# A change to a kernel

A Trainium2 kernel in raw Bass. Each change is traced through the code before it is run; then its result is given, and at the end why.

## The inputs

From the reference program:

~~~python
kernel_name = 'mk_recurrent_d1_jaxref_r4_cfdb0b'
_drawn_inputs = setup_inputs
def setup_inputs(seed: int=0):
    np.random.seed(seed)
    _w = jnp.asarray
    def _L0_attn_setup():
        import jax, jax.numpy as jnp
        import numpy as np
        B, T, D, H = (4, 512, 256, 16)
        HD = D // H
        def l2_norm(x, eps=1e-12):
            return x / jnp.maximum(jnp.linalg.norm(x, axis=-1, keepdims=True), eps)
        key = jax.random.key(seed)
        ks = jax.random.split(key, 11)
        std = 0.02
        w = lambda k, shape: jax.random.normal(k, shape, jnp.float32) * std
        return dict(x=jax.random.normal(ks[0], (B, T, D), jnp.float32), Wq=w(ks[1], (D, D)), Wk=w(ks[2], (D, D)), Wv=w(ks[3], (D, D)), Wgamma=w(ks[4], (D, H)), Wf1=w(ks[5], (D, HD)), Wf2=w(ks[6], (HD, D)), Wog1=w(ks[7], (D, HD)), Wog2=w(ks[8], (HD, D)), norm_w=jnp.ones((D,), jnp.float32), Wo=w(ks[9], (D, D)))
    _L0_attn_in = _L0_attn_setup()
    def _L0_ffn_setup():
        import jax, jax.numpy as jnp
        import numpy as np
        B, S, D = (2, 512, 256)
        E, K, DFF = (8, 2, 4 * 256)
        EPS_GATE = 1e-08
        EPS_LN = 1e-05
        key = jax.random.key(seed)
        ks = jax.random.split(key, 4)
        scaled = lambda k, shape, fan: jax.random.normal(k, shape, jnp.float32) / np.sqrt(fan).astype(np.float32)
        return {'x': jax.random.normal(ks[0], (B, S, D), jnp.float32), 'Wg': scaled(ks[1], (D, E), D), 'bg': jnp.zeros((E,), jnp.float32), 'W1': scaled(ks[2], (E, D, DFF), D), 'b1': jnp.zeros((E, DFF), jnp.float32), 'W2': scaled(ks[3], (E, DFF, D), DFF), 'b2': jnp.zeros((E, D), jnp.float32), 'gamma': jnp.ones((D,), jnp.float32), 'beta': jnp.zeros((D,), jnp.float32)}
    _L0_ffn_in = _L0_ffn_setup()
    _d = {'L0_attn_x': _L0_attn_in['x'], 'L0_attn_Wq': _L0_attn_in['Wq'], 'L0_attn_Wk': _L0_attn_in['Wk'], 'L0_attn_Wv': _L0_attn_in['Wv'], 'L0_attn_Wgamma': _L0_attn_in['Wgamma'], 'L0_attn_Wf1': _L0_attn_in['Wf1'], 'L0_attn_Wf2': _L0_attn_in['Wf2'], 'L0_attn_Wog1': _L0_attn_in['Wog1'], 'L0_attn_Wog2': _L0_attn_in['Wog2'], 'L0_attn_norm_w': _L0_attn_in['norm_w'], 'L0_attn_Wo': _L0_attn_in['Wo'], 'L0_ffn_Wg': _L0_ffn_in['Wg'], 'L0_ffn_bg': _L0_ffn_in['bg'], 'L0_ffn_W1': _L0_ffn_in['W1'], 'L0_ffn_b1': _L0_ffn_in['b1'], 'L0_ffn_W2': _L0_ffn_in['W2'], 'L0_ffn_b2': _L0_ffn_in['b2'], 'L0_ffn_gamma': _L0_ffn_in['gamma'], 'L0_ffn_beta': _L0_ffn_in['beta']}
    _x0 = _d['L0_attn_x']
    _d['L0_attn_x'] = jax.random.normal(jax.random.fold_in(jax.random.key(seed), 1), (8, 512, 256), dtype=_x0.dtype)
    del _x0
    return _d
def setup_inputs(seed=0):
    import zlib
    import numpy as np
    out = dict(_drawn_inputs(seed))
    spreads = {'L0_attn_norm_w': (1.0, 0.2),
     'L0_ffn_bg': (0.0, 0.1),
     'L0_ffn_b1': (0.0, 0.365),
     'L0_ffn_b2': (0.0, 0.1),
     'L0_ffn_gamma': (1.0, 0.2),
     'L0_ffn_beta': (0.0, 0.404)}
    factors = {'L0_attn_Wgamma': 8.0,
     'L0_attn_Wf1': 8.0,
     'L0_attn_Wf2': 8.0,
     'L0_attn_Wog1': 8.0,
     'L0_attn_Wog2': 8.0}
    for name, (base, spread) in spreads.items():
        noise = np.random.default_rng([zlib.crc32(name.encode()), seed]).standard_normal(out[name].shape)
        drawn = base * np.exp(spread * noise) if base else spread * noise
        out[name] = jnp.asarray(drawn.astype(out[name].dtype))
    for name, factor in factors.items():
        out[name] = (out[name] * factor).astype(out[name].dtype)
    return out
~~~

## The kernel

This version passes the check below. Parts that the changes do not touch are left out, as marked.

~~~python
from contextlib import ExitStack
import concourse.bass as bass
from concourse import mybir
F32 = mybir.dt.float32
ALU = mybir.AluOpType
ACT = mybir.ActivationFunctionType
AX = mybir.AxisListType
P = 128
B, T, D = 8, 512, 256
H, HD = 16, 16
E, DFF = 8, 1024
KC = D // P
FC = DFF // P
NT = B * T // P
# ... lines 15 to 17 left out
MT = 256
MH = MT // P
NM = (2 * B * T - E) // MT + E
RING = 16
NP = RING // 2
NCH = T // RING
ROW = HD + 1
CHAIN = 9
EPS = 1e-5
ZR = 3
ZP = P
ZN = NM * MT // (ZP * ZR)
RS = 4
OB = 6
SL = 4
FR = 16
# ... lines 34 to 39 stand in the diff
GM = 4
YR = 3
SR = 4
RB = 3
GATED = 3
SHARED = 7
LAND0, LAND_STEP = 390.0, 15.9
PAIR_STEP = 3.83
def build(nc, x, wq, wk, wv, wgamma, wf1, wf2, wog1, wog2, norm_w, wo,
          wg, bg, w1, b1, w2, b2, gamma, beta, out):
    ctx = ExitStack()
    with ctx:
# ... lines 52 to 55 left out
        def sem(name):
            return ctx.enter_context(nc.semaphore(name))
        rec_d = nc.dram_tensor("rec_d", [NCH, RING, B, H, REC], F32, kind="Internal").ap()
# ... lines 59 to 61 left out
        x_acc = sb("x_acc", [P, NT, XW])
        ident = sb("ident", [P, P])
        tri = sb("tri", [P, P])
        ones = sb("ones", [P, P])
# ... lines 66 to 70 left out
        wo_sb = sb("wo_sb", [P, KC, D])
# ... lines 72 to 81 left out
        stats = sb("stats", [P, NT, 6])
        nmean = sb("nmean", [P, NT])
        var = sb("var", [P, NT])
        rstd = sb("rstd", [P, NT])
        shift = sb("shift", [P, NT])
        lt = sb("lt", [P, 3, 8])
        neghalf = sb("neghalf", [P, NT])
# ... lines 89 to 93 left out
        xTs = [xT2[:, n, :, :] for n in range(2)]
        t1 = [sb(f"t1_{n}", [2 * HD, P]) for n in range(2)]
        work = sb("work", [P, 32 * D])
# ... lines 97 to 129 left out
        gT = sb("gT", [P, 2, KC, 2 * P])
        o4 = YR * 2 * GM * D
        yab = wts[:, 0:o4].rearrange("p (r c g d) -> p r c g d", r=YR, c=2, g=GM)
        yn = wts[:, o4:o4 + 2 * GM * D].rearrange("p (u d) -> p u d", u=2 * GM)
        rbh = sb("rbh", [P, RB, RING, REC])
        state = sb("state", [P, SR, HD, HD])
        prod_a = sb("prod_a", [P, NP, 3, HD, ROW])
# ... lines 137 to 139 left out
        cross = sb("cross", [P, 2, NP, HD])
        pair = sb("pair", [P, 2, NP])
        obh = sb("obh", [P, OB, RING, HD])
        psA = [ps(f"psA{n}", [P, 512]) for n in range(2)]
        psB = [ps(f"psB{n}", [P, 512]) for n in range(2)]
# ... lines 145 to 159 stand in the diff
        s_pool0 = sem("s_pool0")
        s_id = sem("s_id")
        s_st = sem("s_st")
# ... lines 163 to 208 left out
        s_hb = sem("s_hb")
        s_y = sem("s_y")
        s_ys = sem("s_ys")
# ... lines 212 to 218 left out
        s_yl = [sem(f"s_yl{n}") for n in range(YR)]
        s_yab = sem("s_yab")
# ... lines 221 to 223 left out
        s_g2 = sem("s_g2")
        s_rb = [sem(f"s_rb{n}") for n in range(RB)]
# ... lines 226 to 232 left out
        s_og = sem("s_og")
        s_od = [sem(f"s_od{n}") for n in range(OB)]
        s_fl = [sem(f"s_fl{n}") for n in range(SL)]
# ... lines 236 to 244 stand in the diff
        s_sgm = sem("s_sgm")
        s_xl = [sem(f"s_xl{n}") for n in range(SL)]
        s_res = sem("s_res")
        s_out = [sem(f"s_out{n}") for n in range(SL)]
# ... lines 249 to 255 left out
        xs_v = xs_d.rearrange("(t s p) d -> t p s d", s=MH, p=P)
        y_v = y_d[0:2 * NT * P, :].rearrange("(c g n p) d -> c g p n d", c=2, n=GM, p=P)
# ... lines 258 to 269 left out
        def prepared(c):
            return 8 * min(c + 1, SHARED + 1) + (c >= SHARED) + 3 * max(0, c - SHARED)
        def shared(g):
            return g // NP >= SHARED
# ... lines 274 to 279 stand in the diff
            n, u = g % NP, g // NP % RB
            wide = [P, 2, HD, HD]
            rows = rbh[:, u, 2 * n:2 * n + 2, :].rearrange("p j c -> p (j c)")[:, F_:2 * REC - F_ + 2 * A_]
# ... lines 283 to 285 left out
        def read_left(eng, g):
            n, u = (g - 1) % NP, (g - 1) // NP % RB
            eng.tensor_tensor(prod_q[:, g % SR, 0, :, 0:HD], state[:, g % SR, :, :],
                              over_v(rbh[:, u, 2 * n + 1, Q_:Q_ + HD]), ALU.mult).then_inc(s_q, 1)
        def read_found(eng, g):
            n, u = g % NP, g // NP % RB
            eng.tensor_tensor(prod_q[:, g % SR, 1, :, 0:HD], state[:, g % SR, :, :],
                              over_v(rbh[:, u, 2 * n, Q_:Q_ + HD]), ALU.mult).then_inc(s_q, 1)
        def read_both(eng, g):
            n, u = g % NP, g // NP % RB
# ... lines 296 to 300 left out
        def _(sp):
            def load_x(g):
                for n in range(*STATS[g]):
                    sp.dma_start(x_acc[:, n, 0:D], x_v[n]).then_inc(s_x[g], 16)
# ... lines 305 to 309 left out
            for w, lo, hi in ((wv, 0, D), (wgamma, D, D + H), (wg, D + H, D + H + E)):
                sp.dma_start(w_vgg[:, :, lo:hi], w.rearrange("(c p) n -> p c n", p=P)).then_inc(s_w, 16)
# ... lines 312 to 317 left out
            sp.dma_start(wo_sb[:, :, :], wo.rearrange("(c p) n -> p c n", p=P)).then_inc(s_c, 16)
# ... lines 319 to 337 left out
            def next_chunk(c):
                sp.wait_ge(s_og, c + 1)
                sp.wait_ge(s_recd[(c + RB) % RS], 16 * ((c + RB) // RS + 1))
# ... lines 341 to 356 left out
            for u in range(2):
                sp.wait_ge(s_yd[u], 16 * MH * ((NM + 1 - u) // 2))
            def fetch(n):
                sp.wait_ge(s_od[n % OB], 16 * (n // OB + 1))
                if n >= FR:
                    sp.wait_ge(s_oT, n - FR + 1)
                if n >= SL:
                    sp.wait_ge(s_fb, n - SL + 1)
                sp.dma_start(f_on[:, n % FR, :], o_r[n]).then_inc(s_fl[n % SL], 16)
            def fetch_x(n):
                if n >= SL:
                    sp.wait_ge(s_out[n % SL], 16 * (n // SL))
                sp.dma_start(fx[:, n % SL, :], x_v[n]).then_inc(s_xl[n % SL], 16)
            def store(n):
                sp.wait_ge(s_res, n + 1)
# ... lines 372 to 395 stand in the diff
        @block.gpsimd
        def _(pool):
            pool.memset(w_up[:, :], 0.0).then_inc(s_pool0, 1)
            pool.memset(zero[:, :], 0.0).then_inc(s_pool0, 1)
            pool.iota(x_acc[:, :, D + 1], [[P, NT]], base=0, channel_multiplier=1,
# ... lines 401 to 404 left out
            pool.memset(ident[:, :], 0.0).then_inc(s_id, 1)
            pool.memset(tri[:, :], 1.0).then_inc(s_id, 1)
            pool.memset(ones[:, :], 1.0).then_inc(s_id, 1)
            pool.memset(neghalf[:, :], -0.5).then_inc(s_id, 1)
# ... lines 409 to 416 left out
            def scales(g):
                lo, hi = STATS[g]
                pool.wait_ge(s_var, g + 1)
                pool.tensor_tensor(rstd[:, lo:hi], var[:, lo:hi], neghalf[:, lo:hi], ALU.pow).then_inc(s_pr, 1)
                pool.wait_ge(s_pr, g + 1)
                pool.tensor_tensor(shift[:, lo:hi], nmean[:, lo:hi], rstd[:, lo:hi], ALU.mult).then_inc(s_rstd, hi - lo)
            def factors(n, u, first, last):
# ... lines 424 to 432 left out
                pool.tensor_tensor(rinv[:, u, :], ssm[:, u, :], neghalf[:, 0:H], ALU.pow).then_inc(s_ng, 1)
# ... lines 434 to 446 left out
            def scatter(n, c):
                pool.indirect_dma_start(xs_d, bass.IndirectOffsetOnAxis(idx[:, 2 * n + c:2 * n + c + 1], 0),
                                        x_acc[:, n, :], None).then_inc(s_sc, 16)
# ... lines 450 to 452 left out
            pool.tensor_copy(x_acc[:, :, D], gs[:, 4, :]).then_inc(s_idx, 1)
            pool.tensor_scalar(x_acc[:, :, D + 1], x_acc[:, :, D + 1], float(NT * P), None, ALU.add).then_inc(s_idx, 1)
# ... lines 455 to 458 left out
            def number(t):
                v = t % 2
                pool.wait_ge(s_xg[v], 16 * (t // 2 + 1))
                if t >= 2:
                    pool.wait_ge(s_yd[v], 16 * MH * (t // 2))
                pool.tensor_copy(ids[:, v, :], xg[v][:, :, D + 1]).then_inc(s_ids, 1)
            def land(t, q):
                v = t % 2
                pool.wait_ge(s_ids, t + 1)
                if t >= 1:
                    pool.wait_ge(s_yd[1 - v], 16 * MH * ((t + 1) // 2))
                if t >= 2:
                    pool.wait_ge(s_yd[v], 16 * MH * (t // 2))
                pool.wait_ge(s_ys, t * MH + (q + 3))
                pool.indirect_dma_start(y_d, bass.IndirectOffsetOnAxis(ids[:, v, q:q + 1], 0),
                                        ysb[v][:, q, :], None).then_inc(s_yd[v], 16)
            def spreads(j):
                lo, hi = 2 * j, 2 * j + 2
                pool.wait_ge(s_sq, hi)
                pool.tensor_scalar(ysq[:, lo:hi], ysq[:, lo:hi], 1.0 / D, EPS, ALU.mult, ALU.add).then_inc(s_yp, 1)
                pool.wait_ge(s_yp, 2 * j + 1)
                pool.tensor_tensor(yrs[:, lo:hi], ysq[:, lo:hi], neghalf[:, lo:hi], ALU.pow).then_inc(s_yp, 1)
                pool.wait_ge(s_yp, 2 * j + 2)
                pool.wait_ge(s_ynm, j + 1)
                pool.tensor_tensor(ysh[:, lo:hi], ynm[:, lo:hi], yrs[:, lo:hi], ALU.mult).then_inc(s_yr, 1)
            def products(g):
                c, n = g // NP, g % NP
                pool.wait_ge(s_chain, g * CHAIN + 1)
                if n == 0 and c == SHARED:
                    pool.wait_ge(s_prep, prepared(c))
                if n == 0 and c > SHARED:
                    pool.wait_ge(s_pp, 3 * (c - SHARED))
# ... lines 491 to 494 left out
                    read_found(pool, g)
                else:
                    read_both(pool, g)
# ... lines 498 to 506 stand in the diff
                pool.tensor_tensor(fx[:, n % SL, :], fx[:, n % SL, :], f_sg[:, n % SL, :], ALU.add).then_inc(s_res, 1)
            def prepare_part(c, part):
                u, done = c % RB, 3 * (c - SHARED - 1)
                rows = rbh[:, u, :, :].rearrange("p (n j) c -> p n (j c)", j=2)
                wide = [P, NP, 2, HD]
# ... lines 512 to 515 left out
                if part == 0:
                    pool.wait_ge(s_rb[u], c // RB * 16 + 16)
# ... lines 518 to 522 left out
                    pool.wait_ge(s_pp, done + 2)
                    pool.tensor_tensor(fk, fk, both(REC + F_), ALU.mult).then_inc(s_pp, 1)
            number(0)
            landed = 0
# ... lines 527 to 556 stand in the diff
        @block.scalar
        def _(act):
            def normal(n):
                act.wait_ge(s_rstd, n + 1)
                act.activation(x_acc[:, n, 0:D], x_acc[:, n, 0:D], ACT.Identity, bias=shift[:, bass.ds(n, 1)],
                               scale=rstd[:, bass.ds(n, 1)]).then_inc(s_xn, 1)
            def turned(n, u, first):
# ... lines 564 to 567 left out
                act.activation(xTs[u][:, :, :], psT[u][:, 0:D].rearrange("p (c t) -> p c t", c=KC), ACT.Copy)\
# ... lines 569 to 571 left out
            def silus(n, u4, first, last):
# ... lines 573 to 579 left out
                act.activation(t1[u][:, :], psT[u][0:2 * HD, D:D + P], ACT.Copy).then_inc(s_t1, 1)
# ... lines 581 to 585 left out
                act.activation(sg[:, u, :], psA[u][:, :], ACT.Sigmoid).then_inc(s_sg, 1)
# ... lines 587 to 591 left out
                act.activation(gam[:, u, :], psB[u][:, D:D + H], ACT.Sigmoid).then_inc(s_gam, 1)
                act.activation(rec[:, u4, :, V_:V_ + HD], heads(psB[u][:, 0:D]), ACT.Copy).then_inc(s_v, 1)
# ... lines 594 to 609 left out
            act.activation(b1_sb[:, :], psT[0][:, 0:E * FC], ACT.Copy).then_inc(s_b1, 1)
            act.wait_ge(s_c, 16 * N_C)
            act.activation(wo_sb[:, 0, :], wo_sb[:, 0, :], ACT.Copy, scale=nw[:, 0:1]).then_inc(s_hb, 4)
            act.activation(wo_sb[:, 1, :], wo_sb[:, 1, :], ACT.Copy, scale=nw[:, 1:2]).then_inc(s_ys, 2)
# ... lines 614 to 626 left out
            def turn_rows(t, v):
                act.wait_ge(s_xgT, t + 1)
                act.activation(xgT[:, :, :], psT[0][:, :].rearrange("p (c t) -> p c t", c=KC), ACT.Copy).then_inc(s_xgs, 1)
            def expert_tile(t, v, first, last):
                e = act.value_load(etab[0:1, bass.ds(t, 1)], min_val=0, max_val=E - 1)
                for m in range(FC):
                    act.wait_ge(s_h, t * (FC // 2) + (m // 2 + 1))
                    act.activation(hT[:, m, :], psA[m // 2 % 2][:, m % 2 * MT:(m % 2 + 1) * MT], ACT.Gelu,
                                   bias=b1_sb[:, bass.ds(e * FC + m, 1)]).then_inc(s_hb, 1)
# ... lines 636 to 640 left out
                for q in range(MH):
                    act.wait_ge(s_y, t * MH + (q + 1))
                    if not first:
                        act.wait_ge(s_yd[v], (t // 2) * (16 * MH))
                    act.activation(ysb[v][:, q, :], psF[q][:, 0:D], ACT.Copy, scale=xg[v][:, q, D:D + 1]).then_inc(s_ys, 1)
                if last == 0:
                    load_w2(later, v)
                if last == 0:
                    act.wait_ge(s_ys, t * MH + (MH + 2))
# ... lines 650 to 666 left out
            for u in range(2):
                act.wait_ge(s_yd[u], 16 * MH * ((NM + 1 - u) // 2))
            def load_y(g):
                for c in range(2):
                    act.dma_start(yab[:, g % YR, c, :, :], y_v[c, g]).then_inc(s_yl[g % YR], 16)
            def summed(n):
                return sums[n // 2 % 2][:, n % 2 * D:(n % 2 + 1) * D]
            def moments(j):
                lo, hi = 2 * j, 2 * j + 2
                act.wait_ge(s_yab, j + 1)
                for n in range(lo, hi):
                    if j > 0:
                        act.wait_ge(s_sq, n - 1)
                    act.activation(junk[:, n % 2, :], summed(n), ACT.Copy, accum_out=ysum[:, n:n + 1]).then_inc(s_sum, 1)
                act.wait_ge(s_sum, hi)
                act.activation(ynm[:, lo:hi], ysum[:, lo:hi], ACT.Copy, scale=-1.0 / D).then_inc(s_ynm, 1)
                act.wait_ge(s_ynm, j + 1)
                for n in range(lo, hi):
                    act.activation(junk[:, n % 2, :], summed(n), ACT.Square, bias=ynm[:, n:n + 1],
                                   accum_out=ysq[:, n:n + 1]).then_inc(s_sq, 1)
            def normed(j):
                act.wait_ge(s_yr, j + 1)
                for n in range(2 * j, 2 * j + 2):
                    if j >= GM:
                        act.wait_ge(s_yT, j - GM + 1)
                    act.activation(yn[:, n % (2 * GM), :], summed(n), ACT.Identity, bias=ysh[:, n:n + 1],
                                   scale=yrs[:, n:n + 1]).then_inc(s_yn, 1)
            def silu_g(j):
                act.wait_ge(s_yT, j + 1)
                if j >= 2:
                    act.wait_ge(s_gB, j - 1)
                for c in range(KC):
                    act.activation(gT[:, j % 2, c, :], psT[0][:, c * 2 * P:(c + 1) * 2 * P], ACT.Silu,
# ... lines 700 to 736 stand in the diff
                pe.wait_ge(s_xn, n + 1)
                if not first:
                    pe.wait_ge(s_t1, n - 1)
                for c in range(KC):
                    mm = pe.transpose(psT[u][:, c * P:(c + 1) * P], x_acc[:, n, c * P:(c + 1) * P], ident[:, :])
                mm.then_inc(s_T, 1)
            def project(n, u, first, last):
# ... lines 744 to 746 left out
                for c in range(KC):
                    mm = pe.matmul(psT[u][0:2 * HD, D:D + P], w_low[:, c, :], xTs[u][:, c, :],
                                   start=(c == 0), stop=(c == KC - 1))
                mm.then_inc(s_L, 1)
                if not first:
                    pe.wait_ge(s_kq, n - 1)
                for c in range(KC):
                    mm = pe.matmul(psA[u][:, :], xTs[u][:, c, :], w_kq[:, c, :], start=(c == 0), stop=(c == KC - 1))
                mm.then_inc(s_A, 1)
# ... lines 756 to 758 left out
                for c in range(KC):
                    mm = pe.matmul(psB[u][:, 0:D + H + E], xTs[u][:, c, :], w_vgg[:, c, :],
                                   start=(c == 0), stop=(c == KC - 1))
                mm.then_inc(s_Bp, 1)
# ... lines 763 to 772 left out
            pe.transpose(psT[0][:, 0:E * FC], b1_rows[:, :], ident[0:E * FC, 0:E * FC]).then_inc(s_b1t, 1)
            pe.wait_ge(s_kq, NT)
            pe.wait_ge(s_lg, NT)
            pe.wait_ge(s_sel, 1)
# ... lines 777 to 782 stand in the diff
                for c in range(KC):
                    for q in range(MH):
                        mm = pe.transpose(psT[0][:, c * MT + q * P:c * MT + (q + 1) * P],
                                          xg[v][:, q, c * P:(c + 1) * P], ident[:, :])
                mm.then_inc(s_xgT, 1)
            def expert_tile(t, v, nth, last):
# ... lines 789 to 791 left out
                for m in range(FC):
                    if m % 2 == 0:
                        pe.wait_ge(s_hb, t * FC + (m + 2))
                    for c in range(KC):
                        mm = pe.matmul(psA[m // 2 % 2][:, m % 2 * MT:(m % 2 + 1) * MT], w1_sb[v][:, c, m * P:(m + 1) * P],
                                       xgT[:, c, :], start=(c == 0), stop=(c == KC - 1))
                    if m % 2 == 1:
                        mm.then_inc(s_h, 1)
# ... lines 800 to 802 left out
                for q in range(MH):
                    pe.wait_ge(s_ys, t * MH + (q + 1))
                    for m in range(FC):
                        if q == 0:
                            pe.wait_ge(s_hb, t * FC + (m + 5))
                        pe.matmul(psF[q][:, 0:D], hT[:, m, q * P:(q + 1) * P], w2_sb[v][:, m, :],
                                  start=(m == 0), stop=False)
                    pe.matmul(psF[q][:, 0:D], ones[0:1, :], b2_flat[:, bass.ds(e * D, D)], start=False, stop=True)\
                        .then_inc(s_y, 1)
            turn_rows(0, 0, 0)
            with pe.Fori(0, (NM - 1) // 2) as tp:
                for v in range(2):
                    expert_tile(tp * 2 + v, v, tp, False)
            expert_tile(NM - 1, 0, (NM - 1) // 2, True)
            def add_experts(j):
                g = j // 2
                pe.wait_ge(s_yl[g % YR], 32 * (g // YR + 1))
                if j >= 2:
                    pe.wait_ge(s_yn, 2 * (j - 1))
                for n in range(2 * j, 2 * j + 2):
                    for c in range(2):
                        mm = pe.matmul(sums[j % 2][:, n % 2 * D:(n % 2 + 1) * D], ident[:, :], yab[:, g % YR, c, n % GM, :],
                                       start=(c == 0), stop=(c == 1))
# ... lines 826 to 833 stand in the diff
                    for n in range(2 * j, 2 * j + 2):
                        mm = pe.transpose(psT[0][:, (2 * c + n % 2) * P:(2 * c + n % 2 + 1) * P],
                                          yn[:, n % (2 * GM), c * P:(c + 1) * P], ident[:, :])
                mm.then_inc(s_yT, 1)
            def turn_back(j):
                pe.wait_ge(s_gT, KC * (j + 1))
                if j > 0:
                    pe.wait_ge(s_g2, 2 * j)
                for n in range(2):
                    for c in range(KC):
# ... lines 844 to 874 stand in the diff
                st = stats[:, lo:hi, :]
                n = hi - lo
                me, mo, ve, vo = st[:, :, 1], st[:, :, 4], st[:, :, 2], st[:, :, 5]
                dve.tensor_tensor(lt[:, 1, 0:n], me, mo, ALU.subtract).then_inc(count, 1)
                dve.tensor_tensor(lt[:, 0, 0:n], me, mo, ALU.add).then_inc(count, 1)
                dve.tensor_tensor(lt[:, 2, 0:n], ve, vo, ALU.add).then_inc(count, 1)
                dve.wait_ge(count, at + 1)
                dve.scalar_tensor_tensor(out=lt[:, 1, 0:n], in0=lt[:, 1, 0:n], scalar=D / 4.0, in1=lt[:, 1, 0:n],
                                         op0=ALU.mult, op1=ALU.mult).then_inc(count, 1)
                dve.wait_ge(count, at + 2)
                dve.tensor_scalar(nmean[:, lo:hi], lt[:, 0, 0:n], -0.5, None, ALU.mult).then_inc(count, 1)
                dve.wait_ge(count, at + 4)
                dve.tensor_tensor(lt[:, 2, 0:n], lt[:, 2, 0:n], lt[:, 1, 0:n], ALU.add).then_inc(count, 1)
                dve.wait_ge(count, at + 6)
            def in_stats(g):
                lo, hi = STATS[g]
                dve.wait_ge(s_x[g], 16 * (hi - lo))
                for n in range(lo, hi):
                    dve.bn_stats(stats[:, n, :], x_acc[:, n, 0:D]).then_inc(s_st, 1)
                dve.wait_ge(s_st, hi)
                spread(lo, hi, s_stc, 6 * g)
                dve.tensor_scalar(var[:, lo:hi], lt[:, 2, 0:hi - lo], 1.0 / D, EPS, ALU.mult, ALU.add).then_inc(s_var, 1)
# ... lines 897 to 907 left out
            def square_sums(n):
                u = n % 2
                dve.wait_ge(s_v, n + 1)
                dve.tensor_tensor(logits[:, n, :], psB[u][:, D + H:D + H + E], bg_bc[:, :], ALU.add).then_inc(s_lg, 1)
# ... lines 912 to 914 left out
                dve.tensor_reduce(ss[:, u, :], heads(ksq), AX.X, ALU.add).then_inc(s_ss, 1)
# ... lines 916 to 926 left out
            def route():
# ... lines 928 to 940 left out
                dve.tensor_tensor(ex, logits[:, :, :], over_e(0), ALU.subtract).then_inc(s_gt, 1)
# ... lines 942 to 955 left out
                dve.tensor_tensor(sel.rearrange("p (t e) -> p t e", e=E), m1, m2, ALU.add).then_inc(s_sel, 1)
# ... lines 957 to 961 left out
                dve.tensor_tensor(x_acc[:, :, D], gs[:, 2, :], gs[:, 0, :], ALU.mult).then_inc(s_gate1, 1)
# ... lines 963 to 970 left out
                link(dve.tensor_tensor(nte[:, 2, :], nte[:, 1, :], nte[:, 0, :], ALU.subtract))
                link(dve.tensor_scalar(nte[:, 2, :], nte[:, 2, :], float(MT), None, ALU.mult))
                link(dve.tensor_tensor(cum[:, :, :], cum[:, :, :], tot[:, :, :], ALU.subtract))
                link(dve.tensor_tensor(cum[:, :, :], cum[:, :, :], psT[0][:, 0:NT * E].rearrange("p (t e) -> p t e", e=E), ALU.add))
                link(dve.tensor_tensor(cum[:, :, :], cum[:, :, :], nte[:, 2, :].unsqueeze(1).broadcast_to(wide), ALU.add))
                for c, mask in enumerate((m1, m2)):
                    link(dve.tensor_tensor(mask, mask, cum[:, :, :], ALU.mult))
                    link(dve.tensor_reduce(slot[:, :, c], mask, AX.X, ALU.add))
                across = [P, NM, E - 1]
                link(dve.tensor_tensor(cmpt[:, :, :], tidx[:, :].unsqueeze(2).broadcast_to(across),
                                       nte[:, 1, 0:E - 1].unsqueeze(1).broadcast_to(across), ALU.is_ge))
                link(dve.tensor_reduce(etab_f[:, :], cmpt[:, :, :], AX.X, ALU.add))
                dve.tensor_copy(etab[:, :], etab_f[:, :]).then_inc(s_slot, 2)
            def out_stats(n):
                dve.wait_ge(s_fl[n % SL], 16 * (n // SL + 1))
# ... lines 986 to 1000 stand in the diff
                k1, q1 = tok[:, :, 0, K_:K_ + HD], tok[:, :, 0, Q_:Q_ + HD]
                first = prepared(c - 1)
                dve.tensor_tensor(cross[:, 1, :, :], a2, k1, ALU.mult).then_inc(s_prep, 1)
# ... lines 1004 to 1009 left out
                dve.tensor_reduce(pair[:, :, :], cross[:, :, :, :], AX.X, ALU.add).then_inc(s_prep, 1)
                dve.wait_ge(s_prep, first + 6)
                dve.tensor_tensor(f1, f1, f2_, ALU.mult).then_inc(s_prep, 1)
                if c >= SHARED:
                    dve.tensor_copy(home_a, a1).then_inc(s_prep, 1)
                dve.wait_ge(s_prep, prepared(c))
            def prepared_rows(c, u):
                dve.wait_ge(s_pp, 3 * (c - SHARED))
                dve.wait_ge(s_chain, c * NP * CHAIN)
                tok = rbh[:, u, :, :].rearrange("p (n j) c -> p n j c", j=2)
                dve.tensor_copy(prod_a[:, :, 0:3:2, :, HD], tok[:, :, :, V_:V_ + HD]).then_inc(s_prep, 1)
                dve.tensor_copy(home_a, tok[:, :, 0, A_:A_ + HD]).then_inc(s_prep, 1)
                dve.tensor_reduce(pair[:, :, :], cross[:, :, :, :], AX.X, ALU.add).then_inc(s_prep, 1)
# ... lines 1023 to 1025 left out
            def sum_row(g, side):
                row = 2 * g - 1 + side
                c = row // RING
                dve.wait_ge(s_q, min(2 * g + 1, T))
                dve.wait_ge(s_chain, min(g + 1, T // 2) * CHAIN)
                if row % RING == 0 and c >= OB:
                    dve.wait_ge(s_od[c % OB], c // OB * 16)
                dve.tensor_reduce(obh[:, c % OB, row % RING, :], prod_q[:, g % SR, side, :, :], AX.X, ALU.add).then_inc(s_o, 1)
            def two_steps(g, tile=None):
# ... lines 1035 to 1047 left out
                dve.tensor_reduce(ubuf[:, par, :, :], prod_a[:, n, 0:3:2, :, :], AX.X, ALU.add).then_inc(s_chain, 1)
# ... lines 1049 to 1065 left out
                dve.tensor_tensor(decayed, decayed, outer[:, 0, :, :], ALU.add).then_inc(s_chain, 1)
# ... lines 1067 to 1071 left out
                dve.tensor_tensor(new, decayed, outer[:, 1, :, :], ALU.add).then_inc(s_chain, 2)
                if g > 1:
                    sum_row(g - 2, 1)
            def two_shared_steps(g, out_tile=None):
                n, u, par = g % NP, g // NP % RB, g % 2
                old, new = state[:, g % SR, :, :], state[:, (g + 1) % SR, :, :]
                u1, u2, raw = home_u[:, par, 0, :], home_u[:, par, 1, :], ubuf[:, par, 1, :]
                done = g * CHAIN + 1
                dve.wait_ge(s_chain, done)
                dve.tensor_tensor(prod_a[:, n, 0, :, 0:HD], old, over_v(home_a[:, n, :]), ALU.mult).then_inc(s_chain, 1)
                sum_row(g - 2, 0)
                dve.wait_ge(s_chain, done + 1)
                dve.tensor_reduce(u1, prod_a[:, n, 0, :, :], AX.X, ALU.add).then_inc(s_chain, 1)
                sum_row(g - 2, 1)
                dve.wait_ge(s_chain, done + 2)
                dve.tensor_tensor(home_o, over_v(rbh[:, u, 2 * n, K_:K_ + HD]), over_k(u1), ALU.mult).then_inc(s_chain, 1)
                dve.wait_ge(s_dec, g + 1)
                dve.tensor_reduce(raw, prod_a[:, n, 2, :, :], AX.X, ALU.add).then_inc(s_chain, 1)
                dve.tensor_scalar(prod_q[:, g % SR, 1, :, HD], u1, pair[:, 0, n:n + 1], None, ALU.mult).then_inc(s_chain, 1)
                dve.wait_ge(s_chain, done + 4)
                dve.scalar_tensor_tensor(out=u2, in0=u1, scalar=pair[:, 1, n:n + 1], in1=raw, op0=ALU.mult, op1=ALU.add)\
                    .then_inc(s_chain, 1)
                dve.wait_ge(s_chain, done + 3)
                dve.tensor_tensor(home_o, prod_a[:, n, 1, :, 0:HD], home_o, ALU.add).then_inc(s_chain, 1)
                dve.wait_ge(s_chain, done + 6)
                dve.tensor_tensor(outer[:, 1, :, :], over_v(rbh[:, u, 2 * n + 1, K_:K_ + HD]), over_k(u2), ALU.mult)\
                    .then_inc(s_chain, 1)
                if out_tile is not None and out_tile < NT - 1:
# ... lines 1100 to 1112 stand in the diff
                if c <= SHARED:
                    prepare(c, u)
                else:
                    prepared_rows(c, u)
                for n in range(NP):
                    if slots is not None and slots + n == NT + 1:
                        route()
                    if n == GATED and 0 < c <= SHARED:
# ... lines 1121 to 1127 stand in the diff
            in_stats(1)
            dve.wait_ge(s_w, 16 * N_W)
            for n in range(HEAD):
                silu(n)
# ... lines 1132 to 1134 left out
                if n + 1 < HEAD:
                    scale_k(n)
                    scale_a(n)
            for r in range(SR):
                dve.memset(prod_q[:, r, 0, :, HD], 0.0).then_inc(s_pad, 1)
# ... lines 1140 to 1146 stand in the diff
                for side in range(2):
                    sum_row(g, side)
# ... lines 1149 to 1155 stand in the diff
            gated(NT - 1)
_INS = ['L0_attn_x', 'L0_attn_Wq', 'L0_attn_Wk', 'L0_attn_Wv', 'L0_attn_Wgamma', 'L0_attn_Wf1', 'L0_attn_Wf2',
        'L0_attn_Wog1', 'L0_attn_Wog2', 'L0_attn_norm_w', 'L0_attn_Wo', 'L0_ffn_Wg', 'L0_ffn_bg', 'L0_ffn_W1',
        'L0_ffn_b1', 'L0_ffn_W2', 'L0_ffn_b2', 'L0_ffn_gamma', 'L0_ffn_beta']
_OUTS = [((B, T, D), 'float32')]
# ... lines 1161 to 1178 left out
~~~

## The check

Each version is built for the chip and then run in the instruction-level simulator with its race detector on. The run must end, and the outputs must be finite and agree with the reference within bounds. A version can fail by a data race, a semaphore race, a deadlock, NaN or inf, wrong values, a read of memory that it has not written, or a refusal by the build. The simulator fills memory that was never written with NaN and refuses most reads of bytes that still belong to an earlier tile.

## Change 1, to the kernel above

~~~diff
--- before.py
+++ after.py
@@ -34,6 +34,8 @@
 XW = D + 2
 HEAD = 4
 WOVEN = NCH - 4
+FIRST = WOVEN * NP - 3
+OUTS = T // 2 - FIRST
 LAG = 5
 STATS = ((0, 4), (4, 8), (8, 16), (16, 24), (24, 32))
 NORMS = tuple((q, q + 4) for q in range(0, NT - 4, 4)) + ((NT - 4, NT - 1), (NT - 1, NT))
@@ -145,15 +147,16 @@
         psF = [ps(f"psF{n}", [P, 512]) for n in range(2)]
         psT = [ps(f"psT{n}", [P, 512]) for n in range(2)]
         sums = [psF[0], psF[1]]
-        home_a = psT[1][:, 0:NP * HD].rearrange("p (n k) -> p n k", n=NP)
         home_u = psB[1][:, 0:4 * HD].rearrange("p (r j v) -> p r j v", r=2, j=2)
         home_o = psB[1][:, 4 * HD:4 * HD + HD * HD].rearrange("p (v k) -> p v k", v=HD)
-        oTs = xTs
+        home_a = psB[1][:, 4 * HD + HD * HD:4 * HD + HD * HD + NP * HD].rearrange("p (n k) -> p n k", n=NP)
         sel = gw[:, 0, :, :].rearrange("p t e -> p (t e)")
         b2_flat = b2_sb[:, :, :].rearrange("a e n -> a (e n)")
         f_on = work[:, 0:FR * D].rearrange("p (u d) -> p u d", u=FR)
         fx, f_sg = (work[:, (FR + n * SL) * D:(FR + (n + 1) * SL) * D].rearrange("p (u d) -> p u d", u=SL)
                     for n in range(2))
+        o5 = (FR + 2 * SL) * D
+        oTs = work[:, o5:o5 + 4 * D].rearrange("p (u h c t) -> p u h c t", u=2, h=2, c=KC)
         s_x = [sem(f"s_x{n}") for n in range(len(STATS))]
         s_w = sem("s_w")
         s_c = sem("s_c")
@@ -236,9 +239,9 @@
         s_fb = sem("s_fb")
         s_fs = sem("s_fs")
         s_fv = sem("s_fv")
-        s_fp = sem("s_fp")
         s_fr = sem("s_fr")
-        s_on = sem("s_on")
+        s_ws = sem("s_ws")
+        s_wc = sem("s_wc")
         s_oT = sem("s_oT")
         s_oTs = sem("s_oTs")
         s_s = sem("s_s")
@@ -274,6 +277,8 @@
         def gate_outputs(eng, c):
             eng.tensor_tensor(obh[:, c % OB, :, :], obh[:, c % OB, :, :], rbh[:, c % RB, :, O_:O_ + HD], ALU.mult)\
                 .then_inc(s_og, 1)
+        def projected(n):
+            return psA[n % 2][:, n // 2 % 2 * D:(n // 2 % 2 + 1) * D]
         def over_v(row):
             return row.unsqueeze(1).broadcast_to([P, HD, HD])
         def decay_and_read(eng, g):
@@ -372,24 +377,24 @@
                 sp.dma_start(out_v[n], fx[:, n % SL, :]).then_inc(s_out[n % SL], 16)
             for n in range(2):
                 fetch(n)
-            for s in range((NCH - WOVEN) * NP):
+            for s in range(OUTS):
                 if s + 2 < NT - 1:
                     fetch(s + 2)
                 if s >= LAG + 1:
                     store(s - LAG - 1)
-                if s + 2 >= LAG:
+                if LAG <= s + 2 < NT + LAG:
                     fetch_x(s + 2 - LAG)
-                if s % NP == GATED:
-                    c = WOVEN + s // NP - 1
+                if (FIRST + s) % NP == GATED:
+                    c = (FIRST + s) // NP - 1
                     sp.wait_ge(s_og, c + 1)
                     if c + RB < NCH:
                         load_chunk(c + RB, c % RB)
                     store_chunk(c)
             store_chunk(NCH - 1)
             fetch(NT - 1)
-            for n in range((NCH - WOVEN) * NP - LAG - 1, NT):
+            for n in range(OUTS - LAG - 1, NT):
                 store(n)
-                if n + 3 < NT:
+                if OUTS + 2 - LAG <= n + 3 < NT:
                     fetch_x(n + 3)
             for u in range(SL):
                 sp.wait_ge(s_out[u], 16 * (NT // SL))
@@ -498,9 +503,7 @@
             def out_scales(q):
                 lo, hi = NORMS[q]
                 pool.wait_ge(s_fv, q + 1)
-                pool.tensor_tensor(rstd[:, lo:hi], var[:, lo:hi], neghalf[:, lo:hi], ALU.pow).then_inc(s_fp, 1)
-                pool.wait_ge(s_fp, q + 1)
-                pool.tensor_tensor(shift[:, lo:hi], nmean[:, lo:hi], rstd[:, lo:hi], ALU.mult).then_inc(s_fr, hi - lo)
+                pool.tensor_tensor(rstd[:, lo:hi], var[:, lo:hi], neghalf[:, lo:hi], ALU.pow).then_inc(s_fr, hi - lo)
             def sum_up(n):
                 pool.wait_ge(s_xl[n % SL], 16 * (n // SL + 1))
                 pool.wait_ge(s_sgm, n + 1)
@@ -527,30 +530,30 @@
             for g in range(SHARED * NP, T // 2):
                 products(g)
                 ready = LAND0 + landed // MH * LAND_STEP
-                if landed < NM * MH and (g - SHARED * NP) * PAIR_STEP + LAND0 >= ready or g >= WOVEN * NP - 1:
+                if landed < NM * MH and (g - SHARED * NP) * PAIR_STEP + LAND0 >= ready or g >= FIRST - 1:
                     while landed < NM * MH:
                         t, q = divmod(landed, MH)
                         land(t, q)
                         if q == 0 and t + 1 < NM:
                             number(t + 1)
                         landed += 1
-                        if g < WOVEN * NP - 1:
+                        if g < FIRST - 1:
                             break
                 if g % NP == GATED and g // NP > SHARED:
                     pool.wait_ge(s_o, g // NP * RING)
                     gate_outputs(pool, g // NP - 1)
                 if 4 <= g % NP < 7 and g // NP + 1 < NCH:
                     prepare_part(g // NP + 1, g % NP - 4)
-                s = g - WOVEN * NP
+                s = g - FIRST
                 if s >= 0:
                     for q, (lo, hi) in enumerate(NORMS):
                         if s == hi:
                             out_scales(q)
                     if s > LAG:
                         sum_up(s - LAG - 1)
-                    if s % 2 == 0:
+                    if s % 2 == 0 and s < NT:
                         spreads(s // 2)
-            for n in range((NCH - WOVEN) * NP - LAG - 1, NT):
+            for n in range(OUTS - LAG - 1, NT):
                 if n == NT - 1:
                     out_scales(len(NORMS) - 1)
                 sum_up(n)
@@ -700,37 +703,33 @@
                                    bias=gb[:, 1, c:c + 1], scale=gb[:, 0, c:c + 1]).then_inc(s_gT, 1)
             def turned_back(j):
                 act.wait_ge(s_gB, j + 1)
-                act.activation(x_acc[:, 2 * j:2 * j + 2, 0:D], psB[0][:, :].rearrange("p (n d) -> p n d", n=2), ACT.Copy)\
-                    .then_inc(s_g2, 2)
-            def out_normed(n):
-                act.wait_ge(s_fr, n + 1)
-                act.activation(f_on[:, n % FR, :], f_on[:, n % FR, :], ACT.Identity, bias=shift[:, n:n + 1],
-                               scale=rstd[:, n:n + 1]).then_inc(s_on, 1)
-            def out_turned(n):
-                act.wait_ge(s_oT, n + 1)
-                if n >= 2:
-                    act.wait_ge(s_s, n - 1)
-                act.activation(oTs[n % 2][:, :, :], psT[0][:, 0:D].rearrange("p (c t) -> p c t", c=KC), ACT.Copy)\
-                    .then_inc(s_oTs, 1)
+                act.activation(x_acc[:, 2 * j:2 * j + 2, 0:D], psB[0][:, :].rearrange("p (n d) -> p n d", n=2), ACT.Copy,
+                               scale=float(D) ** 0.5).then_inc(s_g2, 2)
+            def out_turned(lo, hi):
+                k = lo // 2
+                act.wait_ge(s_oT, hi)
+                if k >= 2:
+                    act.wait_ge(s_s, 2 * k - 2)
+                act.activation(oTs[:, k % 2, lo % 2:lo % 2 + hi - lo, :, :],
+                               psT[1][:, lo % 2 * D:(lo % 2 + hi - lo) * D].rearrange("p (h c t) -> p h c t", c=KC, t=P),
+                               ACT.Copy).then_inc(s_oTs, hi - lo)
             for g in range(YR):
                 load_y(g)
             moments(0)
             for j in range(NT // 2):
                 normed(j)
-                if j % 2 == 1 and j // 2 + YR < NT // GM:
-                    act.wait_ge(s_yab, j + 1)
-                    load_y(j // 2 + YR)
+                if j > 0:
+                    out_turned(2 * j - 2, 2 * j)
+                    turned_back(j - 1)
                 if j + 1 < NT // 2:
                     moments(j + 1)
+                if j % 2 == 0 and j // 2 + YR < NT // GM:
+                    act.wait_ge(s_yab, j + 2)
+                    load_y(j // 2 + YR)
                 silu_g(j)
-                if j > 0:
-                    for n in (2 * j - 2, 2 * j - 1):
-                        out_normed(n)
-                        out_turned(n)
-                turned_back(j)
+            turned_back(NT // 2 - 1)
             for n in range(NT - 2, NT):
-                out_normed(n)
-                out_turned(n)
+                out_turned(n, n + 1)
         @block.tensor
         def _(pe):
             def turn(n, u, first):
@@ -777,6 +776,11 @@
             pe.wait_ge(s_b1, 1)
             pe.matmul(psT[0][:, 0:NT * E], tri[:, :], sel, start=True, stop=True).then_inc(s_cnt, 1)
             pe.matmul(psT[1][:, 0:NT * E], ones[:, :], sel, start=True, stop=True).then_inc(s_cnt, 1)
+            pe.wait_ge(s_hb, 4)
+            pe.wait_ge(s_ys, 2)
+            for c in range(KC):
+                mm = pe.matmul(psB[0][:, 0:D], ones[:, :], wo_sb[:, c, :], start=(c == 0), stop=(c == KC - 1))
+            mm.then_inc(s_ws, 1)
             pe.wait_ge(s_slot, 2)
             def turn_rows(t, v, nth):
                 pe.wait_ge(s_xg[v], nth * 16 + 16)
@@ -826,8 +830,6 @@
                 mm.then_inc(s_yab, 1)
             def turn_y(j):
                 pe.wait_ge(s_yn, 2 * j + 2)
-                if j > 1:
-                    pe.wait_ge(s_oTs, 2 * j - 2)
                 if j > 0:
                     pe.wait_ge(s_gT, KC * j)
                 for c in range(KC):
@@ -844,31 +846,40 @@
                         mm = pe.transpose(psB[0][:, n * D + c * P:n * D + (c + 1) * P], gT[:, j % 2, c, n * P:(n + 1) * P],
                                           ident[:, :])
                 mm.then_inc(s_gB, 1)
-            def out_rows(n):
-                v = n % 2
-                pe.wait_ge(s_on, n + 1)
-                if n >= 1:
-                    pe.wait_ge(s_oTs, n)
+            def out_turn(n):
+                pe.wait_ge(s_fl[n % SL], 16 * (n // SL + 1))
+                if n >= 2:
+                    pe.wait_ge(s_oTs, n // 2 * 2)
                 for c in range(KC):
-                    mm = pe.transpose(psT[0][:, c * P:(c + 1) * P], f_on[:, n % FR, c * P:(c + 1) * P], ident[:, :])
+                    mm = pe.transpose(psT[1][:, n % 2 * D + c * P:n % 2 * D + (c + 1) * P], f_on[:, n % FR, c * P:(c + 1) * P],
+                                      ident[:, :])
                 mm.then_inc(s_oT, 1)
+            def project_out(n):
                 pe.wait_ge(s_oTs, n + 1)
-                if n >= 2:
-                    pe.wait_ge(s_sgm, n - 1)
+                if n >= 4:
+                    pe.wait_ge(s_sgm, n - 3)
                 for c in range(KC):
-                    mm = pe.matmul(psA[v][:, 0:D], oTs[v][:, c, :], wo_sb[:, c, :], start=(c == 0), stop=(c == KC - 1))
+                    mm = pe.matmul(projected(n), oTs[:, n // 2 % 2, n % 2, c, :], wo_sb[:, c, :],
+                                   start=(c == 0), stop=(c == KC - 1))
                 mm.then_inc(s_s, 1)
-            add_experts(0)
+            pe.wait_ge(s_wc, KC)
+            for j in range(2):
+                add_experts(j)
             for j in range(NT // 2):
-                if j + 1 < NT // 2:
-                    add_experts(j + 1)
+                if j > 0:
+                    turn_back(j - 1)
+                    for n in (2 * j - 2, 2 * j - 1):
+                        out_turn(n)
                 turn_y(j)
-                turn_back(j)
+                if j + 2 < NT // 2:
+                    add_experts(j + 2)
                 if j > 0:
                     for n in (2 * j - 2, 2 * j - 1):
-                        out_rows(n)
+                        project_out(n)
+            turn_back(NT // 2 - 1)
             for n in range(NT - 2, NT):
-                out_rows(n)
+                out_turn(n)
+                project_out(n)
         @block.vector
         def _(dve):
             def spread(lo, hi, count, at):
@@ -986,15 +997,31 @@
                 dve.bn_stats(stats[:, n, :], f_on[:, n % FR, :]).then_inc(s_fb, 1)
             def out_spread(q):
                 lo, hi = NORMS[q]
+                st, n = stats[:, lo:hi, :], hi - lo
                 dve.wait_ge(s_fb, hi)
-                spread(lo, hi, s_fs, 6 * q)
-                dve.tensor_scalar(var[:, lo:hi], lt[:, 2, 0:hi - lo], 1.0 / D, EPS, ALU.mult, ALU.add).then_inc(s_fv, 1)
+                if q > 0:
+                    dve.wait_ge(s_fv, q)
+                dve.tensor_tensor(lt[:, 1, 0:n], st[:, :, 1], st[:, :, 4], ALU.subtract).then_inc(s_fs, 1)
+                dve.scalar_tensor_tensor(out=lt[:, 2, 0:n], in0=st[:, :, 2], scalar=D * EPS, in1=st[:, :, 5],
+                                         op0=ALU.add, op1=ALU.add).then_inc(s_fs, 1)
+                dve.wait_ge(s_fs, 3 * q + 1)
+                dve.scalar_tensor_tensor(out=lt[:, 1, 0:n], in0=lt[:, 1, 0:n], scalar=D / 4.0, in1=lt[:, 1, 0:n],
+                                         op0=ALU.mult, op1=ALU.mult).then_inc(s_fs, 1)
+                dve.wait_ge(s_fs, 3 * q + 3)
+                dve.tensor_tensor(var[:, lo:hi], lt[:, 2, 0:n], lt[:, 1, 0:n], ALU.add).then_inc(s_fv, 1)
             def gated(n):
                 dve.wait_ge(s_s, n + 1)
                 dve.wait_ge(s_g2, n + 1)
+                dve.wait_ge(s_fr, n + 1)
                 if n >= SL:
                     dve.wait_ge(s_res, n - SL + 1)
-                dve.tensor_tensor(f_sg[:, n % SL, :], psA[n % 2][:, 0:D], x_acc[:, n, 0:D], ALU.mult).then_inc(s_sgm, 1)
+                dve.scalar_tensor_tensor(out=f_sg[:, n % SL, :], in0=projected(n), scalar=rstd[:, n:n + 1],
+                                         in1=x_acc[:, n, 0:D], op0=ALU.mult, op1=ALU.mult).then_inc(s_sgm, 1)
+            def center_weight():
+                dve.wait_ge(s_ws, 1)
+                for c in range(KC):
+                    dve.scalar_tensor_tensor(out=wo_sb[:, c, :], in0=psB[0][:, 0:D], scalar=-1.0 / D, in1=wo_sb[:, c, :],
+                                             op0=ALU.mult, op1=ALU.add).then_inc(s_wc, 1)
             def prepare(c, u):
                 tok = rbh[:, u, :, :].rearrange("p (n j) c -> p n j c", j=2)
                 a1, a2, f1, f2_ = tok[:, :, 0, A_:A_ + HD], tok[:, :, 1, A_:A_ + HD], tok[:, :, 0, F_:F_ + HD], tok[:, :, 1, F_:F_ + HD]
@@ -1100,13 +1127,15 @@
                     out_stats(out_tile)
                 dve.wait_ge(s_chain, done + 8)
                 dve.tensor_tensor(new, home_o, outer[:, 1, :, :], ALU.add).then_inc(s_chain, 1)
-                if out_tile is not None and out_tile >= LAG:
+                if out_tile is not None and LAG <= out_tile < NT + LAG:
                     gated(out_tile - LAG)
                 for q, (lo, hi) in enumerate(NORMS):
                     if out_tile is not None and out_tile == hi - 1 and hi < NT:
                         out_spread(q)
-            def chunk(c, u, slots=None, outs=None):
+            def chunk(c, u, slots=None):
                 dve.wait_ge(s_rb[u], c // RB * 16 + 16)
+                if c == SHARED - 1:
+                    center_weight()
                 if c == SHARED:
                     dve.wait_ge(s_v, NT)
                     dve.wait_ge(s_gam, NT)
@@ -1121,7 +1150,8 @@
                         dve.wait_ge(s_o, c * RING)
                         gate_outputs(dve, c - 1)
                     if shared(c * NP + n):
-                        two_shared_steps(c * NP + n, outs + n if outs is not None else None)
+                        g = c * NP + n
+                        two_shared_steps(g, g - FIRST if g >= FIRST else None)
                     else:
                         two_steps(c * NP + n, slots + n if slots is not None and slots + n <= NT else None)
             in_stats(0)
@@ -1140,7 +1170,7 @@
             dve.memset(state[:, 0, :, :], 0.0).then_inc(s_chain, 1)
             dve.wait_ge(s_pad, SR)
             for c in range(NCH):
-                chunk(c, c % RB, HEAD + c * NP if c < 4 else None, (c - WOVEN) * NP if c >= WOVEN else None)
+                chunk(c, c % RB, HEAD + c * NP if c < 4 else None)
             dve.wait_ge(s_chain, T // 2 * CHAIN + 1)
             read_left(dve, T // 2)
             for g in (T // 2 - 2, T // 2 - 1):
@@ -1149,7 +1179,7 @@
             sum_row(T // 2, 0)
             dve.wait_ge(s_o, NCH * RING)
             gate_outputs(dve, NCH - 1)
-            for n in range((NCH - WOVEN) * NP - LAG, NT - 1):
+            for n in range(OUTS - LAG, NT - 1):
                 gated(n)
             out_stats(NT - 1)
             out_spread(len(NORMS) - 1)
~~~

### Trace

1. The diff in order:
 - `FIRST = WOVEN*NP - 3`, `OUTS = T//2 - FIRST` are new constants.
 - `home_a` moves from `psT[1]` to `psB[1]`; `oTs` moves into `work`.
 - `s_fp`, `s_on` go; `s_ws`, `s_wc` come. `projected(n)` packs four tiles into the two `psA` banks.
 - SP output loop runs over `OUTS`, with new conditions on `fetch_x` and chunk stores.
 - Pool: `out_scales` keeps only the power; loop offsets use `FIRST`.
 - ACT: `out_normed` goes, `out_turned` copies pairs from `psT[1]`, `turned_back` scales by sqrt(D), and the loop is reordered.
 - PE: column sums of `wo_sb` into `psB[0]`; `out_turn` and `project_out` replace `out_rows`.
 - DVE: new `out_spread`, `gated`, `center_weight`; tile numbering is `g - FIRST`.

2. Constants. NCH = 512/16 = 32, NP = 8, WOVEN = 28, NT = 32. FIRST = 224 - 3 = 221 and OUTS = 256 - 221 = 35, so s runs 0..34. Before, the start was 224 with 32 trips.

3. `home_a` in `psB[1]`: `home_u` takes columns 0..63, `home_o` 64..319, `home_a` 320..447, within 512 fp32. DVE writes it first at c = 7, after `wait_ge(s_v, NT)` and `wait_ge(s_gam, NT)`, which close the ACT reads of the bank. Later PE and ACT lines shown use `psB[0]`, not `psB[1]`. Closed.

4. `oTs` in `work`: o5 = (16+8)*256 = 6144, size 4*256 = 1024, ending at 7168 of 8192 columns. The pair buffer k%2 is rewritten after `wait_ge(s_s, 2*k - 2)`: k = 2 waits 2, and tiles 0 and 1 are then projected. Closed as to reuse; earlier users of that part of `work` stand in omitted lines.

5. Is the algebra the same? (x - mean(x)) @ wo equals x @ (wo - column mean). The ones matmul accumulates both c into column sums; `center_weight` adds -sum/D. The new `var` is ve + vo + D*EPS + D/4*(me-mo)^2, which is D times the former value; its power is rstd/sqrt(D), and `scale=float(D) ** 0.5` on `x_acc` restores it. Equal.

6. `center_weight` ordering. PE waits `s_hb` 4 and `s_ys` 2, so both ACT scalings of `wo_sb` are complete. `psB[0]` is free because `s_lg` at NT follows DVE's `s_v` waits. DVE waits `s_ws` 1 at c = 6, after the routing in chunk 3 (28 + 5 = 33). PE waits `s_wc` 2 before the output stage. No cycle.

7. `out_spread`: three `s_fs` increments per q; waits 3q+1 and 3q+3 fit. `s_fv` q protects `lt`. `s_fr` rises by hi-lo per group; `gated(0)` at s = 5 needs `out_scales(0)` at Pool s = 4, fed by `out_spread(0)` at DVE s = 3. The tail does `gated(30)`, then stats for 31, then `gated(31)`. Counts agree.

8. `psT[1]` between PE and ACT: `out_turn(2)` waits `s_oTs` 2, and ACT waits `s_oT` 2 before reading both halves. In the tail, `project_out(30)` waits `s_oTs` 31 before `out_turn(31)`. PE and ACT never meet in the bank.

9. `psA`: can PE write a bank DVE is reading? `projected(0)` and `projected(2)` are both in `psA[0]`, columns 0..255 and 256..511. `project_out(2)` has no `s_sgm` wait, and `project_out(n)` waits only n-3. `gated(0)` sits at DVE s = 5. `project_out(2)` follows ACT's `normed(2)`, hence Pool's `spreads(2)` at s = 4. Nothing shown orders `gated(0)` against `project_out(2)`. The Trainium skill's PSUM page says two engines on one bank and quadrant collide even at disjoint columns. In time, the write comes soon after Pool's s = 4 and the read at the end of DVE's s = 5, so the two may miss each other. This remains a possible fault that depends on timing and on how the detector treats banks.

10. SP loop: which chunk does a fetch need? `fetch(n)` begins with `sp.wait_ge(s_od[n % OB], 16 * (n // OB + 1))`. `sum_row` frees slot c%OB at `c // OB * 16`, so each stored chunk adds 16 to `s_od[c % OB]`. Tile n therefore needs `store_chunk(n)`; the body of `store_chunk` is left out, but those two waits fix its count.

11. Where are the stores now? `(FIRST + s) % NP == GATED` with 221 % 8 = 5 holds at s = 6, 14, 22, 30. The chunks are 227//8-1 = 27, 235//8-1 = 28, 243//8-1 = 29, 251//8-1 = 30.
 - s = 0: `fetch(2)`, long since stored.
 - s = 25: `fetch(27)`; stored at s = 6.
 - s = 26: `fetch(28)`; stored at s = 14.
 - s = 27: `fetch(29)`; stored at s = 22.
 - s = 28: 30 < 31, so `fetch(30)`; chunk 30 is stored at s = 30.
 Before the change the store of chunk 30 came at s = 27 (28 + 3 - 1 = 30), one trip ahead of `fetch(30)`.

12. Can the wait at s = 28 be met otherwise? It asks `s_od[0]` >= 16*(30//6+1) = 96, from chunks 0, 6, 12, 18, 24 and 30. Without chunk 30 the semaphore stands at 80. The only call that stores chunk 30 is two trips later on the same SP stream, behind the blocking wait. SP never issues it. DVE then stops at `out_stats(30)`, s = 30, whose `s_fl[2]` needs the fetch. Every schedule ends here.

13. Remaining SP places: `fetch_x` covers 0..31 (s + 2 - 5 up to 31 at s = 34), and the tail condition starts at 32, so it adds none. Stores 0..28 in the loop, then 29..31. Closed.

14. Ranking. The SP self-wait at s = 28 is certain and independent of timing. The shared `psA` bank is unordered and would be met earlier if the detector flags it, but that is only possible. The forecast is a hang with SP waiting for a store that stands behind its own wait.

Verdict before the run: it deadlocks (chance of passing: 3 in 100).

### Result

The version failed with a data race.

~~~text
PsumBankConflict: PSUM bank conflict (core 0): DVE READ(psA0) and the earlier PE WRITE(psA0) both use PSUM bank 0, partitions 0-31, and nothing orders them: the earlier instruction is PE instruction #1829 and engine DVE is only synchronized with PE instructions through #1809.
Prior Instruction I-5542 :  PE Matmult out=[dt.float32@psA0_set+256:[[512, 128], [1, 256]]] in=[dt.float32@wo_sb_set+256:[[512, 128], [1, 256]], dt.float32@work_set+6784:[[8192, 128], [1, 128]]] start_tensor_calc=False stop_tensor_calc=True tile_size=(128, 128) tile_position=(0, 0)  update:S[s_s]++1
Current Instruction I-12176 : DVE TensorScalarPtr wait:S[s_fr]>=1 out=[dt.float32@work_set+5120:[[8192, 128], [1, 256]]] in=[dt.float32@psA0_set:[[512, 128], [1, 256]], dt.float32@rstd_set:[[32, 128], [1, 1]], dt.float32@x_acc_set:[[8256, 128], [1, 256]]] op0=AluOpType.mult reverse0=False op1=AluOpType.mult reverse1=False apply_transpose=False is_tensor_scalar_addr=False is_scalar_tensor_tensor=True is_tensor_tensor_scan=False negate_second_output=False  update:S[s_sgm]++1
~~~

## Trying a fix

Step 9 found it: DVE I-12176, `gated(0)`, reads psA0 while PE I-5542, `project_out(2)`, writes psA0+256. PE must wait for `gated(n - 2)`, hence `s_sgm` at n-1. Step 12's blocked fetch is mended too, and `out_scales(8)`, which now comes up at s = 32.

~~~diff
--- before.py
+++ after.py
@@ -379,5 +379,5 @@
                 fetch(n)
             for s in range(OUTS):
-                if s + 2 < NT - 1:
+                if s + 2 < NT - 2:
                     fetch(s + 2)
                 if s >= LAG + 1:
@@ -391,4 +391,6 @@
                         load_chunk(c + RB, c % RB)
                     store_chunk(c)
+                    if c == NT - 2:
+                        fetch(c)
             store_chunk(NCH - 1)
             fetch(NT - 1)
@@ -548,5 +550,5 @@
                 if s >= 0:
                     for q, (lo, hi) in enumerate(NORMS):
-                        if s == hi:
+                        if s == hi and hi < NT:
                             out_scales(q)
                     if s > LAG:
@@ -857,6 +859,6 @@
             def project_out(n):
                 pe.wait_ge(s_oTs, n + 1)
-                if n >= 4:
-                    pe.wait_ge(s_sgm, n - 3)
+                if n >= 2:
+                    pe.wait_ge(s_sgm, n - 1)
                 for c in range(KC):
                     mm = pe.matmul(projected(n), oTs[:, n // 2 % 2, n % 2, c, :], wo_sb[:, c, :],
~~~

`gated(n - 2)` needs only earlier projections, so the new wait makes no cycle. `fetch(30)` now follows `store_chunk(30)` at s = 30; DVE waits there in `out_stats(30)`, but Pool's `gate_outputs` for chunk 30 needs only earlier rows. Pool leaves `out_scales(8)` to its tail, since `out_spread(8)` comes after DVE's last pair. What remains is a race late in the output stage, or in left-out lines. A pass is likely. Chance of passing: 82 in 100.

The patched version passed the check.

The pass bears out the three mends together; none was tested alone, nor was the patched version run on a chip. The race is cured: `s_sgm` at n-1 also orders `project_out(4)` after `gated(2)`. Given up is the second tile per bank as a buffer. "`gated(n - 2)` needs only earlier projections" is false: it also waits on `s_g2`, `s_fr` and, from tile 4, `s_res`; these make no cycle either.

## Why change 1 failed

The rule, from the message: a PE write and a DVE read in one PSUM bank and the same partitions need an ordering, whatever the columns. Before the change each bank held one tile, and `pe.wait_ge(s_sgm, n - 1)` held the write back until that tile was read.

For the hangs the rule is that a stream must not block on a count that only its own later instruction, or an instruction that stands behind a wait for such a later one, can supply. `out_spread(8)` runs in DVE's tail, after the pairs at s = 33 and 34, which need Pool's `products`; Pool would wait for its `s_fv` 9 at s = 32.

On a chip this race can raise an error and give wrong values: the Trainium skill's PSUM page measures `PSUM_COLLISION` and wrong reads even at disjoint columns, when the accesses coincide (not run here).

The trace in hindsight. Step 9 found the exact pair, then discounted it: "the two may miss each other" and "how the detector treats banks". The check asks for order, not overlap in time, and the step had already cited the page that makes disjoint columns collide. Step 14 then put the later hang above it as "certain". The pair is met at `gated(0)`, DVE s = 5; the hang needs SP s = 28, so the race is reported first.

Steps 10 to 12 recount correctly, given that `store_chunk`'s body is left out: a second fault, likely real but never run by itself. Step 7 missed a third. It says "Counts agree", yet with `OUTS` at 35 the Pool loop reaches s = 32, the `hi` of the last group, which the 32 trips before the change never did. The patched version mends all three.

To carry over. When a change packs more tiles into a PSUM bank at new columns, check that every write into the bank is ordered against every read by another engine in the same 32-partition quadrant. If no wait does so, count it as met at its own trip, even where timing seems to keep the accesses apart. When a loop gains trips, test each condition on its counter at the new values.
